# A change to a kernel

A Trainium2 kernel in Tile for eight cores. Each change is traced through the code before it is run; then its result is given, and at the end why.

## The inputs

From the reference program:

~~~python
kernel_name = 'mk_xattn_ffn_d1_seqx_r8_d9a661'
~~~

The reference program's inputs, by name, type and shape, before any split over the cores:

~~~text
x: bfloat16 [2, 512, 128]
ctx_1024: bfloat16 [2, 32, 128]
L0_xattn_Wq: bfloat16 [128, 128]
L0_xattn_Wk: bfloat16 [128, 128]
L0_xattn_Wv: bfloat16 [128, 128]
L0_xattn_Wo: bfloat16 [128, 128]
L0_xattn_bo: bfloat16 [128]
L0_ffn_centroids: bfloat16 [8, 128]
L0_ffn_gamma: bfloat16 [8, 128]
L0_ffn_beta: bfloat16 [8, 128]
L0_ffn_W1: bfloat16 [8, 512, 128]
L0_ffn_b1: bfloat16 [8, 512]
L0_ffn_W2: bfloat16 [8, 128, 512]
L0_ffn_b2: bfloat16 [8, 128]
~~~

## The kernel

This version passes the check below.

~~~python
import numpy as np
import ml_dtypes
from concourse import mybir
import concourse.bass as bass
from concourse.libnrt import PhysicalAddress, get_dma_mask_from_physical, logical_to_physical_core_id
BF = mybir.dt.bfloat16
F32 = mybir.dt.float32
U32 = mybir.dt.uint32
AF = mybir.ActivationFunctionType
ALU = mybir.AluOpType
AX = mybir.AxisListType
EPS = 1e-5
SCALE = float(np.float32(1.0) / np.sqrt(np.float32(8.0)))
NEG = -1e30
def input_shard_spec():
    return {
        "x": ("core_a", ("core_b", "hbm"), None),
        "ctx_1024": ("core_a", None, None),
    }
def kernel(tc, ins, outs):
    nc = tc.nc
    with tc.tile_pool(name="sb", bufs=1) as sb, \
         tc.tile_pool(name="wk", bufs=3) as wk, \
         tc.tile_pool(name="ps", bufs=1, space=bass.MemoryType.PSUM) as ps:
        with tc.manual_schedule():
            _body(tc, nc, ins, outs[0], sb, wk, ps)
def _body(tc, nc, ins, out, sb, wk, ps):
    def T(shape, dt=BF, name=None):
        return sb.tile(shape, dt, name=name)
    def tp(shape, dt=BF, name=None):
        return ps.tile(shape, dt, name=name, tag="t", bufs=2)
    def hp(shape, dt=F32, name=None):
        return ps.tile(shape, dt, name=name, tag="h", bufs=3)
    V, A, P, PE = nc.vector, nc.scalar, nc.gpsimd, nc.tensor
    ones = T([128, 128], name="ones")
    V.memset(ones[:], 1.0)
    ctx = T([128, 128], name="ctx")
    V.memset(ctx[:], 0.0)
    sm = T([128, 128], name="sm")
    V.memset(sm[:], 0.0)
    zer = T([128, 128], name="zer")
    V.memset(zer[:], 0.0)
    b2p = T([128, 128], name="b2p")
    V.memset(b2p[:], 0.0)
    b1p = T([128, 512], name="b1p")
    V.memset(b1p[:], 0.0)
    b2q = T([128, 128], name="b2q")
    V.memset(b2q[:], 0.0)
    aug = T([128, 128], name="aug")
    V.memset(aug[:], 0.0)
    V.memset(aug[:, 0:1], 1.0)
    IC = T([128, 265], name="IC")
    V.memset(IC[:, 264:265], -1.0 / 128)
    cst = T([128, 3], F32, name="cst")
    V.memset(cst[:, 0:1], EPS)
    V.memset(cst[:, 1:2], float(np.log(SCALE)))
    V.memset(cst[:, 2:3], EPS * EPS)
    inv_e = T([128, 1], F32, name="inv_e")
    V.memset(inv_e[:], float(np.exp(-1.0)))
    iota = T([128, 8], F32, name="iota")
    for e in range(8):
        V.memset(iota[:, e:e + 1], float(e))
    b1x = T([128, 3, 512], name="b1x")
    every = T([128, 2, 512], name="every")
    V.memset(every[:], 0.0)
    wq_n = T([128, 128], name="wq_n")
    nc.sync.dma_start(out=wq_n[:], in_=ins["L0_xattn_Wq"][:])
    wk_n = T([128, 128], name="wk_n")
    A.dma_start(out=wk_n[:], in_=ins["L0_xattn_Wk"][:])
    A.preload_act_table_set("natural_log_exp_and_others")
    xs = T([128, 128], name="xs")
    nc.sync.dma_start(out=xs[:], in_=ins["x"][0])
    pidt = T([128, 1], U32, name="pidt")
    nc.sync.dma_start(out=pidt[:], in_=nc.partition_id_tensor[:].broadcast_to([128, 1]))
    wv_n = T([128, 128], name="wv_n")
    nc.sync.dma_start(out=wv_n[:], in_=ins["L0_xattn_Wv"][:])
    nc.sync.dma_start(out=sm[0:8], in_=ins["L0_ffn_centroids"][:])
    nc.sync.dma_start(out=sm[8:16], in_=ins["L0_ffn_gamma"][:])
    nc.sync.dma_start(out=sm[16:24], in_=ins["L0_ffn_beta"][:])
    nc.sync.dma_start(out=sm[24:25], in_=ins["L0_xattn_bo"][:].unsqueeze(0))
    w1T = []
    for i in range(4):
        w = T([128, 1024], name=f"w1T{i}")
        nc.sync.dma_start_transpose(
            out=w[:].unsqueeze(1), in_=ins["L0_ffn_W1"][2 * i:2 * i + 2].rearrange("e f d -> (e f) d"))
        w1T.append(w)
    w2T = []
    for i in range(2):
        w = T([128, 4, 512], name=f"w2T{i}")
        nc.sync.dma_start_transpose(
            out=w[:], in_=ins["L0_ffn_W2"][4 * i:4 * i + 4].rearrange("e d f -> (e d) f"))
        w2T.append(w)
    P.dma_start(out=ctx[0:32], in_=ins["ctx_1024"][0])
    ident = T([128, 128], name="ident")
    P.affine_select(out=ident[:], in_=ones[:], pattern=[[-1, 128]], base=0, channel_multiplier=1,
                    compare_op=ALU.is_equal, fill=0.0)
    perm = T([128, 128], name="perm")
    P.affine_select(out=perm[:].rearrange("p (j q) -> p j q", j=4), in_=ones[:].rearrange("p (j q) -> p j q", j=4),
                    pattern=[[-1, 4], [-4, 32]], base=0, channel_multiplier=1,
                    compare_op=ALU.is_equal, fill=0.0)
    wo_n = T([128, 128], name="wo_n")
    P.dma_start(out=wo_n[:], in_=ins["L0_xattn_Wo"][:])
    kmg = T([128, 2, 8], name="kmg")
    P.affine_select(out=kmg[:], in_=ones[:, 0:16].rearrange("p (g h) -> p g h", h=8),
                    pattern=[[-64, 2], [-8, 8]], base=0, channel_multiplier=1,
                    compare_op=ALU.is_ge, fill=0.0)
    P.affine_select(out=kmg[:], in_=kmg[:], pattern=[[64, 2], [8, 8]], base=7, channel_multiplier=-1,
                    compare_op=ALU.is_ge, fill=0.0)
    R = T([128, 256], name="R")
    P.affine_select(out=R[:].rearrange("p (h k) -> p h k", k=32),
                    in_=ones[:, 0:32].unsqueeze(1).broadcast_to([128, 8, 32]),
                    pattern=[[0, 8], [-1, 32]], base=0, channel_multiplier=1,
                    compare_op=ALU.is_equal, fill=0.0)
    M0 = T([128, 128], name="M0")
    P.affine_select(out=M0[:].rearrange("p (j q) -> p j q", j=4), in_=zer[:].rearrange("p (j q) -> p j q", j=4),
                    pattern=[[1, 4], [4, 32]], base=0, channel_multiplier=-1,
                    compare_op=ALU.is_ge, fill=NEG)
    bm = T([128, 4, 8], name="bm")
    P.affine_select(out=bm[:], in_=ones[:, 0:32].rearrange("p (g h) -> p g h", h=8),
                    pattern=[[-32, 4], [0, 8]], base=0, channel_multiplier=1,
                    compare_op=ALU.is_ge, fill=0.0)
    P.affine_select(out=bm[:], in_=bm[:], pattern=[[32, 4], [0, 8]], base=31, channel_multiplier=-1,
                    compare_op=ALU.is_ge, fill=0.0)
    bmf = bm[:].rearrange("p g e -> p (g e)")
    P.tensor_copy(IC[:, 0:128], ident[:])
    P.tensor_scalar_add(IC[:, 128:256], ident[:], -1.0 / 128)
    P.dma_start(out=b2p[0:5], in_=ins["L0_ffn_b2"][0:5])
    P.dma_start(out=b1p[0:5], in_=ins["L0_ffn_b1"][0:5])
    sel = T([128, 5, 128], name="sel")
    P.affine_select(out=sel[:], in_=ones[:].unsqueeze(1).broadcast_to([128, 5, 128]),
                    pattern=[[-1, 5], [0, 128]], base=0, channel_multiplier=1,
                    compare_op=ALU.is_equal, fill=0.0)
    P.memset(b1x[:], 0.0)
    for i in range(3):
        P.memset(b1x[32 * i + 32:32 * i + 33, i, :], NEG)
    P.dma_start(out=b1x[0:1], in_=ins["L0_ffn_b1"][5:8].unsqueeze(0))
    P.dma_start(out=b2q[33:98:32], in_=ins["L0_ffn_b2"][5:8])
    dum = ps.tile([128, 128], F32, name="dum", tag="y", bufs=2)
    def warm(n):
        for _ in range(n):
            PE.matmul(dum[:], lhsT=ones[:], rhs=ones[:], start=True, stop=True)
    warm(21)
    pk = tp([128, 256], name="pk")
    PE.transpose(pk[:, 0:128], wk_n[:], ident[:])
    permf = T([128, 128], F32, name="permf")
    V.tensor_copy(permf[:], perm[:])
    wsum = T([128, 1], F32, name="wsum")
    V.reduce_sum(wsum[:], wq_n[:], axis=AX.X)
    wqc = T([128, 128], name="wqc")
    V.scalar_tensor_tensor(wqc[:], wsum[:].broadcast_to([128, 128]), -1.0 / 128, wq_n[:], op0=ALU.mult, op1=ALU.add)
    kmr = T([128, 8], F32, name="kmr")
    V.tensor_reduce(kmr[:], kmg[:].rearrange("p g h -> p h g"), axis=AX.X, op=ALU.add)
    pq = tp([128, 128], BF, name="pq")
    PE.transpose(pq[:], wqc[:], ident[:])
    pc = hp([128, 128], BF, name="pc")
    PE.transpose(pc[:], ctx[:], ident[:])
    px = hp([128, 128], F32, name="px")
    PE.matmul(px[:], lhsT=xs[:], rhs=perm[:], start=True, stop=True)
    wkT = T([128, 128], name="wkT")
    A.copy(wkT[:], pk[:, 0:128])
    ctxT = T([128, 4, 32], name="ctxT")
    A.copy(ctxT[:], pc[:, 0:32].unsqueeze(1).broadcast_to([128, 4, 32]))
    wqT = T([128, 128], name="wqT")
    pa = T([128, 1], U32, name="pa")
    V.tensor_scalar(pa[:], pidt[:], 3, None, op0=ALU.bitwise_and)
    V.tensor_copy(wqT[:], pq[:])
    xT = T([128, 128], name="xT")
    V.tensor_copy(xT[:], px[:])
    msk = T([128, 128], name="msk")
    V.scalar_tensor_tensor(msk[:], pa[:].broadcast_to([128, 128]), 0.0, M0[:], op0=ALU.is_equal, op1=ALU.mult)
    warm(3)
    pkt = hp([128, 32], name="pkt")
    PE.matmul(pkt[:], lhsT=wkT[:], rhs=ctxT[:, 0, :], start=True, stop=True)
    pqt = tp([128, 128], F32, name="pqt")
    PE.matmul(pqt[:], lhsT=wqT[:], rhs=xT[:], start=True, stop=True)
    warm(1)
    kbd = T([128, 8, 32], name="kbd")
    V.tensor_tensor(
        kbd[:], pkt[:].unsqueeze(1).broadcast_to([128, 8, 32]),
        kmr[:].unsqueeze(2).broadcast_to([128, 8, 32]), op=ALU.mult)
    kbdf = kbd[:].rearrange("p h k -> p (h k)")
    qT = T([128, 128], name="qT")
    A.copy(qT[:], pqt[:])
    st = T([128, 6], F32, name="st")
    mv = T([128, 2], F32, name="mv")
    V.bn_stats(st[:], xs[:])
    V.bn_aggr(mv[:], st[:])
    sc = [hp([128, 256], name=f"sc{j}") for j in range(2)]
    for j in range(2):
        PE.matmul(sc[j][:], lhsT=msk[:], rhs=R[:], start=True, stop=False, skip_group_check=True)
    for j in range(2):
        r = slice(64 * j, 64 * j + 64)
        PE.matmul(sc[j][:], lhsT=qT[r, :], rhs=kbdf[r, :], start=False, stop=True, skip_group_check=True)
    psm = tp([128, 128], BF, name="psm")
    PE.transpose(psm[:], sm[:], ident[:])
    pv = tp([128, 128], name="pv")
    PE.transpose(pv[:], wv_n[:], ident[:])
    pvar = hp([128, 1], F32, name="pvar")
    PE.matmul(pvar[:], lhsT=permf[:], rhs=mv[:, 1:2], start=True, stop=True)
    lv = T([128, 1], F32, name="lv")
    A.activation(lv[:], pvar[:], AF.Ln, bias=cst[:, 0:1])
    A.copy(IC[:, 256:264], psm[:, 0:8])
    rs = T([128, 1], F32, name="rs")
    A.activation(rs[:], lv[:], AF.Exp, scale=-0.5, bias=cst[:, 1:2])
    pwo = hp([128, 265], F32, name="pwo")
    PE.matmul(pwo[:], lhsT=wo_n[:], rhs=IC[:], start=True, stop=True)
    wvT = T([128, 128], name="wvT")
    A.copy(wvT[:], pv[:])
    boB = T([128, 128], name="boB")
    A.copy(boB[:], psm[:, 24:25].broadcast_to([128, 128]))
    gT = T([128, 16], F32, name="gT")
    A.copy(gT[:], psm[:, 8:24])
    nm = T([128, 16], F32, name="nm")
    sd = T([128, 16, 32], F32, name="sd")
    pr = T([128, 16, 32], name="pr")
    for j in range(2):
        V.tensor_reduce(nm[:, 8 * j:8 * j + 8], sc[j][:].rearrange("p (h k) -> p h k", k=32), axis=AX.X, op=ALU.max)
    for j in range(2):
        V.tensor_tensor(sd[:, 8 * j:8 * j + 8, :], sc[j][:].rearrange("p (h k) -> p h k", k=32),
                        nm[:, 8 * j:8 * j + 8].unsqueeze(2).broadcast_to([128, 8, 32]), op=ALU.subtract)
    pvr = tp([128, 4, 32], F32, name="pvr")
    PE.matmul(pvr[:], lhsT=ctxT[:].rearrange("p a b -> p (a b)"), rhs=wvT[:], start=True, stop=True)
    vx = T([128, 4, 32], name="vx")
    V.tensor_tensor(vx[:], pvr[:], bmf.unsqueeze(1).broadcast_to([128, 4, 32]), op=ALU.mult)
    WW = T([128, 265], name="WW")
    A.copy(WW[:], pwo[:])
    for j in range(2):
        A.activation(pr[:, 8 * j:8 * j + 8, :], sd[:, 8 * j:8 * j + 8, :], AF.Exp, scale=rs[:])
    prf = pr[:].rearrange("p h k -> p (h k)")
    pT = T([128, 4, 128], name="pT")
    den = T([128, 16], F32, name="den")
    pps = []
    def ptr(g, pp):
        PE.transpose(pp, prf[:, g * 128:(g + 1) * 128], ident[:])
    pp0 = hp([128, 2, 128], BF, name="pp0")
    ptr(0, pp0[:, 0, :])
    ptr(1, pp0[:, 1, :])
    V.reduce_sum(den[:, 0:8], pr[:, 0:8, :], axis=AX.X)
    x2 = ps.tile([128, 256], F32, name="x2", tag="x2")
    PE.matmul(x2[:], lhsT=xT[:], rhs=IC[:, 0:256], start=True, stop=False)
    PE.matmul(x2[:], lhsT=boB[:], rhs=IC[:, 0:256], start=False, stop=False)
    pc8 = tp([128, 8], F32, name="pc8")
    PE.matmul(pc8[:], lhsT=ones[:], rhs=IC[:, 256:264], start=True, stop=True)
    V.reduce_sum(den[:, 8:16], pr[:, 8:16, :], axis=AX.X)
    pp2 = hp([128, 128], BF, name="pp2")
    ptr(2, pp2[:])
    pp3 = hp([128, 128], BF, name="pp3")
    ptr(3, pp3[:])
    A.copy(pT[:, 0:2, :], pp0[:])
    csum = T([128, 8], F32, name="csum")
    A.copy(csum[:], pc8[:])
    pT2 = T([128, 128], name="pT2")
    V.tensor_copy(pT2[:], pp2[:])
    pT3 = T([128, 128], name="pT3")
    A.copy(pT3[:], pp3[:])
    rec = T([128, 16], F32, name="rec")
    V.reciprocal(rec[:], den[:])
    A.preload_act_table_set("abs_reciprocal_sqrt_and_small")
    yn = T([128, 128], name="yn")
    def attn_out(i, lhs):
        py = tp([128, 2, 32], F32, name=f"py{i}")
        for g in range(2):
            PE.matmul(py[:, g, :], lhsT=lhs[g], rhs=vx[:, 2 * i + g, :], start=True, stop=True)
        V.tensor_tensor(
            yn[:, 64 * i:64 * i + 64].rearrange("p (h e) -> p h e", e=8),
            py[:].rearrange("p g (h e) -> p (g h) e", e=8),
            rec[:, 8 * i:8 * i + 8].unsqueeze(2).broadcast_to([128, 8, 8]), op=ALU.mult)
    attn_out(0, [pT[:, 0, :], pT[:, 1, :]])
    attn_out(1, [pT2[:], pT3[:]])
    hs = {}
    def bias(e):
        h = hp([128, 4, 128], name=f"h{e}") if e % 5 < 3 else tp([128, 4, 128], F32, name=f"h{e}")
        hs[e] = h
        for c in range(4):
            PE.matmul(h[:, c, :], lhsT=b1p[:, c * 128:(c + 1) * 128], rhs=sel[:, e, :],
                      start=(c == 0), stop=False, skip_group_check=True)
    xrz = tp([128, 320], F32, name="xrz")
    xr = xrz[:, 0:9]
    pz = xrz[:, 128:192].bitcast(BF)
    pau = xrz[:, 256:320].bitcast(BF)
    PE.matmul(xr, lhsT=xT[:], rhs=IC[:, 256:265], start=True, stop=False)
    PE.matmul(xr, lhsT=boB[:], rhs=IC[:, 256:265], start=False, stop=False)
    ys = [ps.tile([128, 3, 128], F32, name=f"y{j}", tag="y", bufs=2) for j in range(2)]
    def yslot(e):
        return ys[e % 2][:, e // 2, :]
    def yinit(e):
        PE.matmul(yslot(e), lhsT=sel[:, e, :], rhs=b2p[:], start=(e < 2), stop=False, skip_group_check=True)
    for e in range(2):
        yinit(e)
    pyt = tp([128, 128], name="pyt")
    PE.transpose(pyt[:], yn[:], ident[:])
    yT = T([128, 128], name="yT")
    V.tensor_copy(yT[:], pyt[:])
    for e in range(2, 5):
        yinit(e)
    PE.matmul(x2[:], lhsT=yT[:], rhs=WW[:, 0:256], start=False, stop=True)
    PE.matmul(xr, lhsT=yT[:], rhs=WW[:, 256:265], start=False, stop=True)
    sq = T([128, 128], name="sq")
    ss = T([128, 1], F32, name="ss")
    A.activation(sq[:], x2[:, 128:256], AF.Square, accum_out=ss[:])
    r2 = T([128, 2], F32, name="r2")
    A.activation(r2[:, 1:2], ss[:], AF.Abs_reciprocal_sqrt, scale=(1.0 + EPS) / 128, bias=cst[:, 2:3])
    z = T([128, 128], name="z")
    A.activation(z[:], x2[:, 128:256], AF.Copy, scale=r2[:, 1:2])
    A.activation(r2[:, 0:1], ss[:], AF.Abs_reciprocal_sqrt, scale=1.0 / 128, bias=cst[:, 0:1])
    nmu = T([128, 1], F32, name="nmu")
    V.tensor_copy(nmu[:], xrz[:, 8:9])
    S = T([128, 8], F32, name="S")
    V.scalar_tensor_tensor(S[:], csum[:], nmu[:], xrz[:, 0:8], op0=ALU.mult, op1=ALU.add)
    mx = T([128, 8], F32, name="mx")
    V.max(mx[:], S[:])
    ix = T([128, 8], U32, name="ix")
    V.max_index(ix[:], mx[:], S[:])
    ixf = T([128, 1], F32, name="ixf")
    V.tensor_copy(ixf[:], ix[:, 0:1])
    V.tensor_scalar(aug[:, 32:128:32], iota[:, 5:8], ixf[:], None, op0=ALU.not_equal)
    V.tensor_scalar(aug[:, 33:128:32], iota[:, 5:8], ixf[:], None, op0=ALU.is_equal)
    for e in range(3):
        bias(e)
    PE.transpose(pz, z[:], ident[:])
    bias(3)
    zT = T([128, 128], name="zT")
    zTe = {e: T([128, 128], name=f"zT{e}") for e in range(8)}
    def affine(e, eng, src):
        eng.tensor_scalar(zTe[e][:], src, gT[:, e:e + 1], gT[:, 8 + e:9 + e], op0=ALU.mult, op1=ALU.add)
    us = T([128, 1], F32, name="us")
    V.tensor_scalar(us[:], mx[:, 0:1], r2[:, 0:1], -80.0, op0=ALU.mult, op1=ALU.max)
    affine(0, V, pz)
    affine(1, V, pz)
    V.tensor_copy(zT[:], pz)
    affine(2, V, zT[:])
    augT = T([128, 128], name="augT")
    ue = T([128, 1], F32, name="ue")
    P.tensor_tensor(ue[:], inv_e[:], us[:], op=ALU.pow)
    for e in range(3, 8):
        affine(e, P, zT[:])
    al = T([128, 1], F32, name="al")
    gate = T([128, 5], F32, name="gate")
    xk = T([128, 128], F32, name="xk")
    A.copy(xk[:], x2[:, 0:128])
    acc = T([128, 128], F32, name="acc")
    res = T([128, 128], name="res")
    def relu(eng, dst, src):
        if eng is A:
            A.activation(dst, src, AF.Relu)
        else:
            V.tensor_scalar_max(dst, src, 0.0)
    def up(e):
        h = hs[e]
        for c in range(4):
            o = (e % 2) * 512 + c * 128
            PE.matmul(h[:, c, :], lhsT=w1T[e // 2][:, o:o + 128], rhs=zTe[e][:], start=False, stop=(c == 3),
                      skip_group_check=True)
        a = wk.tile([128, 4, 128], BF, name=f"a{e}", tag="a", bufs=5)
        relu(V if e == 5 else A, a[:], h[:])
        return [a[:, c, :] for c in range(4)]
    def biasm(e):
        h = hp([128, 4, 128], name=f"h{e}")
        hs[e] = h
        for c in range(4):
            PE.matmul(h[:, c, :], lhsT=b1x[:, e - 5, c * 128:(c + 1) * 128], rhs=augT[:],
                      start=(c == 0), stop=False, skip_group_check=True)
    def down(e, a):
        dst = yslot(e) if e < 5 else ym[:]
        for c in range(4):
            PE.matmul(dst, lhsT=a[c], rhs=w2T[e // 4][:, c, (e % 4) * 128:(e % 4 + 1) * 128],
                      start=False, stop=(c == 3 and e not in (5, 6)), skip_group_check=True)
    aa = {}
    aa[0] = up(0)
    PE.transpose(pau, aug[:], ident[:])
    V.tensor_copy(augT[:], pau)
    aa[1] = up(1)
    aa[2] = up(2)
    bias(4)
    V.scalar_tensor_tensor(acc[:], x2[:, 128:256], r2[:, 0:1], xk[:], op0=ALU.mult, op1=ALU.add)
    V.tensor_scalar_add(ue[:], ue[:], 1.0)
    aa[3] = up(3)
    V.reciprocal(al[:], ue[:])
    V.tensor_scalar(gate[:], iota[:, 0:5], ixf[:], al[:], op0=ALU.is_equal, op1=ALU.mult)
    ym = ps.tile([128, 128], F32, name="ym", tag="x2")
    for e in range(8):
        down(e, aa[e])
        if e < 5:
            V.scalar_tensor_tensor(acc[:], yslot(e), gate[:, e:e + 1], acc[:], op0=ALU.mult, op1=ALU.add)
        if e + 5 < 8:
            biasm(e + 5)
        if e + 4 < 8:
            aa[e + 4] = up(e + 4)
        if e == 3:
            PE.matmul(ym[:], lhsT=augT[:], rhs=b2q[:], start=True, stop=False, skip_group_check=True)
    V.scalar_tensor_tensor(res[:], ym[:], al[:], acc[:], op0=ALU.mult, op1=ALU.add)
    rows = out.rearrange("b (p j) f -> p b (j f)", j=4)
    with tc.collective(replica_groups=[list(range(8))], shared_outs=[every[:]], sems=1) as cc:
        (recv,) = cc.sems
        for arm in tc.SwitchCoreId([mybir.EngineType.Pool], n=128):
            rank = arm.logical % 8
            first = arm.logical - rank
            root = logical_to_physical_core_id(first)
            def mask(r):
                return get_dma_mask_from_physical(logical_to_physical_core_id(first + r), root)
            to = PhysicalAddress.from_phys(root)
            p = 32 * (rank % 4)
            for j in range(4):
                cc.remote_dma(every[p:p + 32, rank // 4, 128 * j:128 * j + 128], res[32 * j:32 * j + 32, :],
                              remote_sem=recv, pid=to.pnc, routing_id=to.rid, dma_engine_mask=mask(rank))
            if rank == 0:
                cc.wait_inc(recv, 4 * sum(mask(r).bit_count() for r in range(8)), acquire=[every[:]])
    nc.sync.dma_start(out=rows, in_=every[:])
~~~

## The check

Each version is built for the chip and then run in the instruction-level simulator with its race detector on. The run must end, and the outputs must be finite and agree with the reference within bounds. A version can fail by a data race, a semaphore race, a deadlock, NaN or inf, wrong values, a read of memory that it has not written, or a refusal by the build. The simulator fills memory that was never written with NaN and refuses most reads of bytes that still belong to an earlier tile. Tile gives a tile its slot at its first write; tiles of one tag take their slots in the order in which the code first writes them, while other ready work may be reordered; a deadlock over slots is found when the kernel is built. The race detector takes semaphore waits and drains, with what follows from them, as order. Queue order serves between TensorE's matmuls and transposes, except in the row-tile case below; on another engine it does not order a compute instruction's write after an earlier compute instruction's read, whatever the distance. It also counts as data races, when nothing orders them, two engines on one PSUM bank and 32-partition quadrant, reads included; two matmuls from different row tiles of one tiling mode into one bank and quadrant; and two Pool instructions in which different Q7 cores both read or both write the same 16 partitions, the cores being counted from each operand's start partition. A wait on an engine's compute instruction covers its earlier compute instructions. Most reads of SBUF or PSUM bytes last written under another tensor's name are refused, padding included.

## Change 1, to the kernel above

~~~diff
--- before.py
+++ after.py
@@ -112,8 +112,7 @@
                     pattern=[[0, 8], [-1, 32]], base=0, channel_multiplier=1,
                     compare_op=ALU.is_equal, fill=0.0)
     M0 = T([128, 128], name="M0")
-    P.affine_select(out=M0[:].rearrange("p (j q) -> p j q", j=4), in_=zer[:].rearrange("p (j q) -> p j q", j=4),
-                    pattern=[[1, 4], [4, 32]], base=0, channel_multiplier=-1,
+    P.affine_select(out=M0[:], in_=zer[:], pattern=[[1, 128]], base=0, channel_multiplier=-1,
                     compare_op=ALU.is_ge, fill=NEG)
     bm = T([128, 4, 8], name="bm")
     P.affine_select(out=bm[:], in_=ones[:, 0:32].rearrange("p (g h) -> p g h", h=8),
@@ -142,8 +141,6 @@
     warm(21)
     pk = tp([128, 256], name="pk")
     PE.transpose(pk[:, 0:128], wk_n[:], ident[:])
-    permf = T([128, 128], F32, name="permf")
-    V.tensor_copy(permf[:], perm[:])
     wsum = T([128, 1], F32, name="wsum")
     V.reduce_sum(wsum[:], wq_n[:], axis=AX.X)
     wqc = T([128, 128], name="wqc")
@@ -154,8 +151,8 @@
     PE.transpose(pq[:], wqc[:], ident[:])
     pc = hp([128, 128], BF, name="pc")
     PE.transpose(pc[:], ctx[:], ident[:])
-    px = hp([128, 128], F32, name="px")
-    PE.matmul(px[:], lhsT=xs[:], rhs=perm[:], start=True, stop=True)
+    px = hp([128, 128], BF, name="px")
+    PE.transpose(px[:], xs[:], ident[:])
     wkT = T([128, 128], name="wkT")
     A.copy(wkT[:], pk[:, 0:128])
     ctxT = T([128, 4, 32], name="ctxT")
@@ -168,7 +165,11 @@
     V.tensor_copy(xT[:], px[:])
     msk = T([128, 128], name="msk")
     V.scalar_tensor_tensor(msk[:], pa[:].broadcast_to([128, 128]), 0.0, M0[:], op0=ALU.is_equal, op1=ALU.mult)
-    warm(3)
+    pxp = tp([128, 128], BF, name="pxp")
+    PE.matmul(pxp[:], lhsT=xs[:], rhs=perm[:], start=True, stop=True)
+    xTp = T([128, 128], name="xTp")
+    A.copy(xTp[:], pxp[:])
+    warm(2)
     pkt = hp([128, 32], name="pkt")
     PE.matmul(pkt[:], lhsT=wkT[:], rhs=ctxT[:, 0, :], start=True, stop=True)
     pqt = tp([128, 128], F32, name="pqt")
@@ -185,6 +186,10 @@
     mv = T([128, 2], F32, name="mv")
     V.bn_stats(st[:], xs[:])
     V.bn_aggr(mv[:], st[:])
+    lv = T([128, 1], F32, name="lv")
+    A.activation(lv[:], mv[:, 1:2], AF.Ln, bias=cst[:, 0:1])
+    rs = T([128, 1], F32, name="rs")
+    A.activation(rs[:], lv[:], AF.Exp, scale=-0.5, bias=cst[:, 1:2])
     sc = [hp([128, 256], name=f"sc{j}") for j in range(2)]
     for j in range(2):
         PE.matmul(sc[j][:], lhsT=msk[:], rhs=R[:], start=True, stop=False, skip_group_check=True)
@@ -195,13 +200,7 @@
     PE.transpose(psm[:], sm[:], ident[:])
     pv = tp([128, 128], name="pv")
     PE.transpose(pv[:], wv_n[:], ident[:])
-    pvar = hp([128, 1], F32, name="pvar")
-    PE.matmul(pvar[:], lhsT=permf[:], rhs=mv[:, 1:2], start=True, stop=True)
-    lv = T([128, 1], F32, name="lv")
-    A.activation(lv[:], pvar[:], AF.Ln, bias=cst[:, 0:1])
     A.copy(IC[:, 256:264], psm[:, 0:8])
-    rs = T([128, 1], F32, name="rs")
-    A.activation(rs[:], lv[:], AF.Exp, scale=-0.5, bias=cst[:, 1:2])
     pwo = hp([128, 265], F32, name="pwo")
     PE.matmul(pwo[:], lhsT=wo_n[:], rhs=IC[:], start=True, stop=True)
     wvT = T([128, 128], name="wvT")
@@ -237,7 +236,7 @@
     ptr(1, pp0[:, 1, :])
     V.reduce_sum(den[:, 0:8], pr[:, 0:8, :], axis=AX.X)
     x2 = ps.tile([128, 256], F32, name="x2", tag="x2")
-    PE.matmul(x2[:], lhsT=xT[:], rhs=IC[:, 0:256], start=True, stop=False)
+    PE.matmul(x2[:], lhsT=xTp[:], rhs=IC[:, 0:256], start=True, stop=False)
     PE.matmul(x2[:], lhsT=boB[:], rhs=IC[:, 0:256], start=False, stop=False)
     pc8 = tp([128, 8], F32, name="pc8")
     PE.matmul(pc8[:], lhsT=ones[:], rhs=IC[:, 256:264], start=True, stop=True)
@@ -278,7 +277,7 @@
     xr = xrz[:, 0:9]
     pz = xrz[:, 128:192].bitcast(BF)
     pau = xrz[:, 256:320].bitcast(BF)
-    PE.matmul(xr, lhsT=xT[:], rhs=IC[:, 256:265], start=True, stop=False)
+    PE.matmul(xr, lhsT=xTp[:], rhs=IC[:, 256:265], start=True, stop=False)
     PE.matmul(xr, lhsT=boB[:], rhs=IC[:, 256:265], start=False, stop=False)
     ys = [ps.tile([128, 3, 128], F32, name=f"y{j}", tag="y", bufs=2) for j in range(2)]
     def yslot(e):
@@ -288,7 +287,7 @@
     for e in range(2):
         yinit(e)
     pyt = tp([128, 128], name="pyt")
-    PE.transpose(pyt[:], yn[:], ident[:])
+    PE.matmul(pyt[:], lhsT=yn[:], rhs=perm[:], start=True, stop=True)
     yT = T([128, 128], name="yT")
     V.tensor_copy(yT[:], pyt[:])
     for e in range(2, 5):
~~~

### Trace

1. Hunks in order.
- M0: `affine_select` over a flat `[[1, 128]]` pattern in place of `[[1, 4], [4, 32]]`; SBUF only.
- `permf` (SBUF, F32) and its V copy are removed.
- `px`: tag "h", becomes BF and is written by `PE.transpose(px[:], xs[:], ident[:])`.
- New `pxp`: tag "t", `[128, 128]` BF, written by `PE.matmul` with `rhs=perm[:]`; new SBUF `xTp` copied from it on A; `warm(3)` becomes `warm(2)`.
- `lv` and `rs` move up, and `lv` reads `mv[:, 1:2]` in SBUF.
- `pvar` (tag "h") and its matmul are removed.
- The first `x2` and `xr` matmuls take `xTp`.
- `pyt` (tag "t", default dtype BF) is written by `PE.matmul(..., rhs=perm[:])` in place of `PE.transpose`.

2. M0 and the token order. Before, column j*32+q stood for token 4q+j, since `perm` is one where p = j + 4q. M0 kept 0 where j + 4q - p >= 0. Now column i keeps 0 where i - p >= 0, so key p is masked for token i < p. For i = 0, keys 1 to 31 get NEG; for i = 5, keys 6 and above; for i = 127, none of the 32 keys that R selects. This is the same mask in natural order. `in_=zer[:]` and `out=M0[:]` are both [128, 128] SBUF, legal on GpSimd, and `zer` is memset earlier.

3. Does every attention operand now use natural order? `xT` comes from the transpose of `xs`, so its columns are natural tokens. `qT`, `sc`, `nm`, `sd`, `pr`, `den` and `rec` follow. `mv` comes from `V.bn_stats(st[:], xs[:])`, whose rows are natural tokens, so `rs` per partition matches `sd` without the old `permf` product. `yn` is natural in rows. The product yn.T @ perm puts token 4q+j into column j*32+q, so `yT` is permuted. `xTp` = xs.T @ perm is permuted as well, and both feed `x2` and `xr`. The sum matches, and the output loop still sends `res[32 * j:32 * j + 32, :]` in the permuted order. Values agree.

4. Names and first reads. `permf` was read only by the removed `pvar` matmul. `perm` is written by GpSimd before `warm(21)` and still read by `pxp` and `pyt`. `lv` and `rs` are each created once, before `A.activation(pr..., scale=rs[:])`. `xTp` is written by `A.copy(xTp[:], pxp[:])` before `x2` and `xr`. No read of unwritten bytes appears.

5. Slots of tag "t", bufs 2. First writes run `pk` (slot 0), `pq` (slot 1), `pxp` (slot 0), `pqt` (slot 1), `psm` (0), `pv` (1), `pvr` next. `pxp` needs the release of `pk`, whose only reader is `A.copy(wkT[:], pk[:, 0:128])`, written earlier on A and dependent only on the `pk` transpose. `pqt` needs `V.tensor_copy(wqT[:], pq[:])`, also earlier. `psm` needs `A.copy(xTp...)`, which waits only for the `pxp` matmul. No cycle forms.

6. Slots of tag "h", bufs 3. The order is `pc`, `px`, `pkt`, `sc0`, `sc1`, then `pwo` where `pvar` stood. `sc0` waits for the `ctxT` copy, `sc1` for the `xT` copy, and `pwo` for the `kbd` read of `pkt`. Each reader stands earlier. Removing `pvar` takes one tile out of this order: `pp0` follows `pwo` and needs a buffer of `sc0`, `sc1` or `pwo`; `sc0` is read by the two V loops before it. `pp2` and `pp3` need the others: `sc1` is read by the same V loops, and `pwo` by `A.copy(WW[:], pwo[:])`, which is written before. No reader of these is behind its waiter.

7. A's queue: `wkT`, `ctxT`, `xTp`, `qT`, `lv`, `rs`, then the `IC` copy. `lv` waits on V's `bn_aggr`, which follows `kbd`; `kbd` needs `pkt`, which needs only `wkT` and `ctxT`. No loop. Ln and Exp come while the `natural_log_exp_and_others` set is preloaded, as before. The move also drops the PE step between `mv` and `lv`; the V-to-A dependency on `mv` replaces it and is traced by Tile.

8. Is each new PE operand legal? `px` is a BF output of `PE.transpose` on BF `xs`, the same form as `pc`. `pxp` differs: `pxp = tp([128, 128], BF, name="pxp")`, then `PE.matmul(pxp[:], lhsT=xs[:], rhs=perm[:], start=True, stop=True)`. That is an ordinary matmul with a bf16 PSUM output. The Trainium skill's PSUM page gives TensorE's write as fp32 only on trn2, except transposes, which write the input dtype uncast; bf16 output of ordinary matmuls belongs to another generation.

9. Could the printed code supply the transpose form for `pxp`? The call carries no transpose flag, and its `rhs` is `perm`, not `ident`. In the version before, the identical product went to `px = hp([128, 128], F32, name="px")`. Every ordinary matmul output there is F32 as well: `pkt`, `pqt`, `sc`, `pvar`, `pwo`, `pvr`, `x2`, `pc8`, `py`, `h`, `xr`, `ys`, `ym`, `dum`. Every BF tile is written by `PE.transpose` alone: `pk`, `pq`, `pc`, `psm`, `pv`, `pp0`, `pp2`, `pp3`, `pyt`, `pz`, `pau`. Nothing closes the question for `pxp`.

10. `pyt` repeats it. `tp` defaults to `dt=BF`, and `pyt = tp([128, 128], name="pyt")` is unchanged while its writer became `PE.matmul(pyt[:], lhsT=yn[:], rhs=perm[:], start=True, stop=True)`. A second ordinary matmul writes bf16 to PSUM.

11. If the instruction were accepted, each sum has one nonzero term times one, so bf16 rounding would lose nothing and step 3 would hold. The fault is then one of legality, not of value.

12. Weighing: permutation, slots and order all close. What remains is certain on every schedule: two non-transpose matmuls with bf16 PSUM outputs, against the trn2 rule. The first met is `pxp`, when the kernel is built. The forecast is a refusal by the build; the remaining doubt is whether the builder enforces that rule.

Verdict before the run: the build refuses it (chance of passing: 14 in 100).

### Result

The version was refused by the build.

~~~text
AssertionError: matmul output must be fp32 out.dtype=bfloat16
~~~

## Trying a fix

Steps 8 and 10 found the fault. The message's out.dtype=bfloat16 fits both `pxp`, declared BF, and `pyt`, BF by default; likely `pxp` raised it, being first. Both tiles need F32 PSUM, since their writers must stay matmuls with `perm` to restore the order.

~~~diff
--- before.py
+++ after.py
@@ -166,5 +166,5 @@
     msk = T([128, 128], name="msk")
     V.scalar_tensor_tensor(msk[:], pa[:].broadcast_to([128, 128]), 0.0, M0[:], op0=ALU.is_equal, op1=ALU.mult)
-    pxp = tp([128, 128], BF, name="pxp")
+    pxp = tp([128, 128], F32, name="pxp")
     PE.matmul(pxp[:], lhsT=xs[:], rhs=perm[:], start=True, stop=True)
     xTp = T([128, 128], name="xTp")
@@ -287,5 +287,5 @@
     for e in range(2):
         yinit(e)
-    pyt = tp([128, 128], name="pyt")
+    pyt = tp([128, 128], F32, name="pyt")
     PE.matmul(pyt[:], lhsT=yn[:], rhs=perm[:], start=True, stop=True)
     yT = T([128, 128], name="yT")
~~~

Both permuting matmuls now write fp32, and the copies into `xTp` and `yT` still give BF operands. Each tile takes 512 bytes per partition, within the one bank that its slot already has, so the PSUM total stays at 8 banks. Slot order is unchanged, and each slot's earlier reader stands before its waiter. The remaining risk is a numeric or ordering fault that the early refusal hid; the mask and token orders agree, so a pass is expected. Chance of passing: 92 in 100.

The patched version passed the check.

The run confirms that F32 tiles for both permuting matmuls satisfy the build and that the outputs agree; the patched version was not run on a chip. The patch cures the fault for the check and gives up no part of the change. Neither hunk was tested alone. The text before the patch says "their writers must stay matmuls with `perm`", but a transpose with a reordering copy out of PSUM could give the same order.

## Why change 1 failed

The Trainium skill's PSUM page gives the deciding rule: on trn2 TensorE writes fp32, except transposes, which write the input dtype uncast.

In the kernel before the change, the product of `xs` and `perm` went into `px = hp([128, 128], F32, name="px")`, and `pyt` was filled by `PE.transpose`, so the helper's default dtype was legal there.

On a chip. The build refuses this version, so no program exists and nothing reaches a chip.

The trace in hindsight. Step 8 decided it, and step 10 found the second instance; the patched version gives both tiles F32.

Step 9 has a slip: "Every BF tile is written by `PE.transpose` alone" lists `pz` and `pau`, which are bitcast views of `xrz`, an F32 tile; the finding does not depend on it.

The refusal settles step 12's doubt: the builder does enforce the dtype rule. The pass bears out what steps 3, 5 and 6 say of values and slots, for the patched version. Step 11's claim that bf16 would lose nothing was never run.

To carry over. When a transpose is replaced by an ordinary matmul with a permutation, or a matmul gets a new PSUM tile, check the tile's dtype, the helper's default included: on trn2 an ordinary matmul must write fp32 there, and only a transpose writes its input's dtype.
